# Attention software pipeline: per-operation fractional lags set each engine's issue order, replacing whole-slot stage constants

A Trainium2 kernel in raw Bass, reviewed for correctness before it was run.

## The reference

~~~python
import numpy as np
import jax
import jax.numpy as jnp
def _softmax(x, axis=-1):
    return jax.nn.softmax(x, axis=axis)
def _gelu(x):
    return jax.nn.gelu(x, approximate=True)
def _silu(x):
    return jax.nn.silu(x)
def _sigmoid(x):
    return jax.nn.sigmoid(x)
def _layernorm(x, axis=-1, eps=1e-05):
    m = jnp.mean(x, axis=axis, keepdims=True)
    v = jnp.var(x, axis=axis, keepdims=True)
    return (x - m) / jnp.sqrt(v + eps)
def _scatter_add(tgt, idx, src, axis=0):
    return tgt.at[idx].add(src)
def _segment_sum(src, seg, n):
    return jax.ops.segment_sum(src, seg, n)
kernel_name = 'mk_adj_resnorm_d4_adj_r2_98d737'
def setup_inputs(seed: int=0):
    np.random.seed(seed)
    _w = jnp.asarray
    def _rec_inputs():
        import jax
        import jax.numpy as jnp
        _gk = jax.random.key(seed)
        x = -0.0005207 + 1.001 * jax.random.normal(jax.random.fold_in(_gk, 1), (16, 512, 64), jnp.float32)
        _a = jax.random.bernoulli(jax.random.fold_in(_gk, 2), 0.0078125, (512, 512))
        _a = jnp.logical_or(_a, jnp.swapaxes(_a, -1, -2))
        _a = jnp.logical_or(_a, jnp.eye(512, dtype=bool))
        _af = _a.astype(jnp.float32)
        _af = _af * jax.random.uniform(jax.random.fold_in(_gk, 3), (512, 512), jnp.float32, 0.05, 5.41998)
        adj = _af
        return (x, adj)
    x, adj = _rec_inputs()
    def _L0_gnn_setup():
        import jax, jax.numpy as jnp
        import numpy as np
        B, N, F, L = (4, 4096, 64, 2)
        key = jax.random.key(seed)
        k1, k2, k3 = jax.random.split(key, 3)
        x = jax.random.normal(k1, (B, N, F), dtype=jnp.float32)
        net_params = jax.random.normal(k2, (L * F * F,), dtype=jnp.float32)
        A = jax.random.normal(k3, (N, N), dtype=jnp.float32)
        return {'x': x, 't': 0, 'net_params': net_params, 'A': A}
    _L0_gnn_all = _L0_gnn_setup()
    _L0_gnn_in = {k: v for k, v in _L0_gnn_all.items() if k in ('net_params',)}
    del _L0_gnn_all
    def _L1_gnn_setup():
        import jax, jax.numpy as jnp
        import numpy as np
        NEG_INF = -1e+16
        def gat_layer(x, graph, W, b):
            h = x @ W
            s = jnp.einsum('bnd,bmd->bnm', h, h) * graph
            s = jnp.where(s == 0.0, NEG_INF, s)
            a = jax.nn.softmax(s, axis=2)
            return jnp.einsum('bnm,bmd->bnd', a, h) + b
        key = jax.random.key(seed)
        k1, k2, k3, k4, k5, k6 = jax.random.split(key, 6)
        B, N, C_IN, HID, HEADS, C_OUT = (16, 512, 64, 128, 8, 64)
        flow_x = jax.random.normal(k1, (B, N, C_IN), dtype=jnp.float32)
        graph = jax.random.randint(k2, (N, N), 0, 2).astype(jnp.float32)
        Wh = jax.random.normal(k3, (HEADS, C_IN, HID), dtype=jnp.float32)
        bh = jax.random.normal(k4, (HEADS, HID), dtype=jnp.float32)
        W_out = jax.random.normal(k5, (HID * HEADS, C_OUT), dtype=jnp.float32)
        b_out = jax.random.normal(k6, (C_OUT,), dtype=jnp.float32)
        return {'flow_x': flow_x, 'graph': graph, 'Wh': Wh, 'bh': bh, 'W_out': W_out, 'b_out': b_out}
    _L1_gnn_all = _L1_gnn_setup()
    _L1_gnn_in = {k: v for k, v in _L1_gnn_all.items() if k in ('Wh', 'bh', 'W_out', 'b_out')}
    del _L1_gnn_all
    def _L2_gnn_setup():
        import jax, jax.numpy as jnp
        import numpy as np
        B, N, IN_SIZE, K, OUT = (32, 1024, 64, 2, 64)
        NUM_MATRICES = 2 * K + 1
        key = jax.random.key(seed)
        k1, k2, k3, k4 = jax.random.split(key, 4)
        inputs_and_state = jax.random.normal(k1, (B, N, IN_SIZE), dtype=jnp.float32)
        support0 = jax.random.uniform(k2, (N, N), dtype=jnp.float32) / N
        support1 = jax.random.uniform(k3, (N, N), dtype=jnp.float32) / N
        fan_in, fan_out = (IN_SIZE * NUM_MATRICES, OUT)
        std = 1.414 * np.sqrt(2.0 / (fan_in + fan_out))
        weight = jax.random.normal(k4, (fan_in, fan_out), dtype=jnp.float32) * std
        bias = jnp.zeros((OUT,), dtype=jnp.float32)
        return {'inputs_and_state': inputs_and_state, 'support0': support0, 'support1': support1, 'weight': weight, 'bias': bias}
    _L2_gnn_all = _L2_gnn_setup()
    _L2_gnn_in = {k: v for k, v in _L2_gnn_all.items() if k in ('weight', 'bias')}
    del _L2_gnn_all
    def _L3_gnn_setup():
        import jax, jax.numpy as jnp
        import numpy as np
        B, N, F_IN, F_OUT = (32768, 17, 64, 64)
        key = jax.random.key(seed)
        k1, k2, k3, k4 = jax.random.split(key, 4)
        x = jax.random.normal(k1, (B, N, F_IN), dtype=jnp.float32)
        adj = jax.random.uniform(k2, (N, N), dtype=jnp.float32)
        adj = (adj + adj.T) * 0.5
        weight_self = jax.random.normal(k3, (F_IN, F_OUT), dtype=jnp.float32) * (1.0 / np.sqrt(F_IN))
        weight_neighbor = jax.random.normal(k4, (F_IN, F_OUT), dtype=jnp.float32) * (1.0 / np.sqrt(F_IN))
        bias = jnp.zeros((F_OUT,), dtype=jnp.float32)
        return {'x': x, 'adj': adj, 'weight_self': weight_self, 'weight_neighbor': weight_neighbor, 'bias': bias}
    _L3_gnn_all = _L3_gnn_setup()
    _L3_gnn_in = {k: v for k, v in _L3_gnn_all.items() if k in ('weight_self', 'weight_neighbor', 'bias')}
    del _L3_gnn_all
    return {'x': x, 'adj': adj, 'L0_gnn_net_params': _L0_gnn_in['net_params'], 'L1_gnn_Wh': _L1_gnn_in['Wh'], 'L1_gnn_bh': _L1_gnn_in['bh'], 'L1_gnn_W_out': _L1_gnn_in['W_out'], 'L1_gnn_b_out': _L1_gnn_in['b_out'], 'L2_gnn_weight': _L2_gnn_in['weight'], 'L2_gnn_bias': _L2_gnn_in['bias'], 'L3_gnn_weight_self': _L3_gnn_in['weight_self'], 'L3_gnn_weight_neighbor': _L3_gnn_in['weight_neighbor'], 'L3_gnn_bias': _L3_gnn_in['bias']}
def reference(x, adj, L0_gnn_net_params, L1_gnn_Wh, L1_gnn_bh, L1_gnn_W_out, L1_gnn_b_out, L2_gnn_weight, L2_gnn_bias, L3_gnn_weight_self, L3_gnn_weight_neighbor, L3_gnn_bias):
    import jax
    import jax.numpy as jnp
    def _L0_gnn_ref(x, t, net_params, A):
        import jax, jax.numpy as jnp
        import numpy as np
        B, N, F, L = (4, 4096, 64, 2)
        weights = net_params.reshape(L, F, F)
        z = x.reshape(-1, A.shape[1], F)
        for i in range(L):
            h = jnp.einsum('mn,bnf->bmf', A, z)
            z = jnp.einsum('bmf,fg->bmg', h, weights[i])
            z = jax.nn.relu(z)
        return z
    def _L1_gnn_ref(flow_x, graph, Wh, bh, W_out, b_out):
        import jax, jax.numpy as jnp
        import numpy as np
        NEG_INF = -1e+16
        def gat_layer(x, graph, W, b):
            h = x @ W
            s = jnp.einsum('bnd,bmd->bnm', h, h) * graph
            s = jnp.where(s == 0.0, NEG_INF, s)
            a = jax.nn.softmax(s, axis=2)
            return jnp.einsum('bnm,bmd->bnd', a, h) + b
        heads = jax.vmap(lambda W, b: gat_layer(flow_x, graph, W, b))(Wh, bh)
        H, B, N, D = heads.shape
        cat = jnp.moveaxis(heads, 0, 2).reshape(B, N, H * D)
        x = jax.nn.leaky_relu(cat, negative_slope=0.01)
        out = gat_layer(x, graph, W_out, b_out)
        return jax.nn.leaky_relu(out, negative_slope=0.01)
    def _L2_gnn_ref(inputs_and_state, support0, support1, weight, bias):
        import jax, jax.numpy as jnp
        import numpy as np
        B, N, IN_SIZE, K, OUT = (32, 1024, 64, 2, 64)
        NUM_MATRICES = 2 * K + 1
        x0 = inputs_and_state
        x_stack = [x0]
        for support in (support0, support1):
            x1 = jnp.einsum('ij,bjk->bik', support, x0)
            x_stack.append(x1)
            x_prev, x_curr = (x0, x1)
            for _ in range(2, K + 1):
                x2 = 2.0 * jnp.einsum('ij,bjk->bik', support, x_curr) - x_prev
                x_stack.append(x2)
                x_prev, x_curr = (x_curr, x2)
        x_cat = jnp.concatenate(x_stack, axis=-1)
        out = jnp.einsum('bnf,fo->bno', x_cat, weight) + bias
        return out
    def _L3_gnn_ref(x, adj, weight_self, weight_neighbor, bias):
        import jax, jax.numpy as jnp
        import numpy as np
        B, N, F_IN, F_OUT = (32768, 17, 64, 64)
        out_self = jnp.einsum('bni,io->bno', x, weight_self)
        x_neighbors = jnp.einsum('nm,bmi->bni', adj, x)
        out_neighbors = jnp.einsum('bni,io->bno', x_neighbors, weight_neighbor)
        return out_self + out_neighbors + bias
    x = _layernorm(x + _L0_gnn_ref(x, 0, L0_gnn_net_params, adj), axis=-1)
    x = _layernorm(x + _L1_gnn_ref(x, adj, L1_gnn_Wh, L1_gnn_bh, L1_gnn_W_out, L1_gnn_b_out), axis=-1)
    x = _layernorm(x + _L2_gnn_ref(x, adj, adj, L2_gnn_weight, L2_gnn_bias), axis=-1)
    x = _layernorm(x + _L3_gnn_ref(x, adj, L3_gnn_weight_self, L3_gnn_weight_neighbor, L3_gnn_bias), axis=-1)
    return x
_drawn_inputs = setup_inputs
def setup_inputs(seed=0):
    import zlib
    import numpy as np
    out = dict(_drawn_inputs(seed))
    spreads = {'L2_gnn_bias': (0.0, 0.8), 'L3_gnn_bias': (0.0, 0.8)}
    factors = {'L1_gnn_b_out': 8.0}
    for name, (base, spread) in spreads.items():
        noise = np.random.default_rng([zlib.crc32(name.encode()), seed]).standard_normal(out[name].shape)
        drawn = base * np.exp(spread * noise) if base else spread * noise
        out[name] = jnp.asarray(drawn.astype(out[name].dtype))
    for name, factor in factors.items():
        out[name] = (out[name] * factor).astype(out[name].dtype)
    return out
~~~

## The kernel before

This version passed the check below.

Parts that the change does not touch are left out, as marked.

~~~python
from contextlib import ExitStack
import concourse.bass as bass
from concourse import mybir
ALU = mybir.AluOpType
ACT = mybir.ActivationFunctionType
F32 = mybir.dt.float32
F16 = mybir.dt.float16
BF16 = mybir.dt.bfloat16
AX = mybir.AxisListType.X
P = 128
B = 16
N = 512
F = 64
NB = N // P
H = 8
D = 128
PAIRS = B // 2
COLS = B * F
EPS = 1e-5
SLOPE = 0.01
NEG = -1e16
S_SCALE = 2.0 ** -6
P_SCALE = 2.0 ** 4
H_SCALE = 2.0 ** -3
Q_SCALE = 2.0 ** -4
ARENA = 38912
SEMAPHORES = """
    ld_adj ld_x ld_w ld_b stored
    zeroed consts bd_sum bd_ready wo wd adjx
    at_ps at_hi at_lo wt_ps wt_sb g_ps g_hi g_lo
    xt_ps xt_sb proj_ps q_hi q_done f_done am_ps am_ev xb q1_hi q1_lo
    r_ready mean_sum mean_neg cen sq var_sum var_eps sd rs x_ready
    xd xvh xvl pt_ps u_hi u_lo h2_hi xhh xll
    y_ps y_hi y_lo s_ps s_max s_neg s_exp s_rec s_norm t_ps p_hi p_lo
    av_ps u_sb o_ps bhs c_small c_sb c_hi c_lo h2_ps h2_sb
    pm_cols pm_rows xh2 xl2 xv2h xv2l no_ps g2 lr
"""
L_SCORE = 8
L_EXP = 10
L_NORM = 11
L_TR = 13
U_PREP = 0
U_PROJ = 4
U_AV = 19
U_EVAC = 20
U_OUT = 23
U_CAT = 24
U_SPLIT = 25
U_H2 = 28
U_H2E = 29
TAIL = 32
T_RING = 4
P_RING = 8
V_RING = 8
HEAD_SLOTS = NB * H
def build(nc, x, adj, net, wh, bh, w_out, b_out, w2, b2, w_self, w_nb, b3, out):
    with ExitStack() as ctx:
        def sb(name, shape, dt):
            return ctx.enter_context(nc.sbuf_tensor(name, shape, dt))
        X = sb("X", [P, NB, COLS], F32)
        ADJX = sb("ADJX", [P, NB, N], F32)
        MASK = sb("MASK", [P, NB, N], BF16)
        ATh = sb("ATh", [P, NB, N], F16)
        ATl = sb("ATl", [P, NB, N], F16)
        BD = sb("BD", [P, 7, P], F32)
        ident = sb("ident", [P, P], F32)
        identb = sb("identb", [P, P], BF16)
        IIh = sb("IIh", [P, P], F16)
        II = sb("II", [P, P], F32)
        IIs = sb("IIs", [P, F], F32)
        bout = sb("bout", [P, F], F32)
        bias2 = sb("bias2", [P, F], F32)
        bias3 = sb("bias3", [P, F], F32)
        bhT = sb("bhT", [P, H], F32)
        bhP = sb("bhP", [P, H], F32)
        bhS = sb("bhS", [P, H], F32)
        GS = sb("GS", [P, H, P], F16)
        Wa = sb("Wa", [P, H, D], F16)
        Wb = sb("Wb", [P, H, D], F16)
        WO = sb("WO", [P, H, P], F16)
        stat = sb("stat", [P, 2, 8, B], F32)
        mx = sb("mx", [P, V_RING], F32)
# ... lines 83 to 92 left out
        ADJ = part(NB * N).rearrange("p (i m) -> p i m", i=NB)
        WRAW = part(9 * F).rearrange("p (k f) -> p k f", k=9)
        WH2 = part(H * D).rearrange("p (h d) -> p h d", h=H)
        WT = part(H * P).rearrange("p (h d) -> p h d", h=H)
        WOR = part(H * F).rearrange("p (h d) -> p h d", h=H)
# ... lines 98 to 100 left out
        XT = part(2 * N).rearrange("p (e n) -> p e n", e=2)
        Z = part(NB * COLS).rearrange("p (i c) -> p i c", i=NB)
        F1 = Z
        XB = part(NB * COLS).rearrange("p (i c) -> p i c", i=NB)
        EV = part(2 * COLS).rearrange("p (e c) -> p e c", e=2)
        R = part(2 * COLS).rearrange("p (e c) -> p e c", e=2)
        CEN = part(2 * COLS).rearrange("p (e c) -> p e c", e=2)
        SQ = part(COLS)
        top[0] = 0
        XHH = part(B * N // 2, F16).rearrange("p (b n) -> p b n", b=B)
        G2 = arena[:, 0:NB * COLS].rearrange("p (i c) -> p i c", i=NB)
        XLL = part(B * N // 2, F16).rearrange("p (b n) -> p b n", b=B)
        XV = part(B * N // 2, F16).rearrange("p (b j c) -> p b j c", b=B, j=NB)
        PH = part(N * NB, F16).rearrange("p (e j n) -> p e j n", e=2, j=NB)
        PL = part(N * NB, F16).rearrange("p (e j n) -> p e j n", e=2, j=NB)
        H2h = part(B * N // 2, F16).rearrange("p (b n) -> p b n", b=B)
        H2l = part(B * N // 2, F16).rearrange("p (b n) -> p b n", b=B)
        PR = part(P_RING * N).rearrange("p (r m) -> p r m", r=P_RING)
        TS = part(T_RING * N).rearrange("p (r m) -> p r m", r=T_RING)
        US = part(2 * N).rearrange("p (e n) -> p e n", e=2)
        UA = part(N, F16).rearrange("p (e n) -> p e n", e=2)
        UB = part(N, F16).rearrange("p (e n) -> p e n", e=2)
        CS = part(N)
        C32 = part(N)
        CH = part(N, F16).rearrange("p (e n) -> p e n", e=2)
        CL = part(N, F16).rearrange("p (e n) -> p e n", e=2)
        YS = part(N, F16).rearrange("p (e n) -> p e n", e=2)
        XD = part(N).rearrange("p (i c) -> p i c", i=NB)
        XHH2 = part(N, F16).rearrange("p (e n) -> p e n", e=2)
        XLL2 = part(N, F16).rearrange("p (e n) -> p e n", e=2)
        PS = ctx.enter_context(nc.psum_tensor("PS", [P, 8, N], F32))
        bS = [PS[:, 0, :], PS[:, 1, :]]
        bT = [PS[:, 2, :], PS[:, 3, :]]
        bU, bO, bH, bY = PS[:, 4, :], PS[:, 5, :], PS[:, 6, :], PS[:, 7, :]
        S = {name: ctx.enter_context(nc.semaphore(name)) for name in SEMAPHORES.split()}
        def wait(eng, name, value):
            if isinstance(value, int) and value <= 0:
                return
            eng.wait_ge(S[name], value)
            if eng is nc.gpsimd and not isinstance(value, int):
                eng.nop(nofuse=True)
        block = ctx.enter_context(nc.Block())
        class At:
            def __init__(self, phase, it):
                self.heads = phase == "heads"
                self.it = it
                self.base = HEAD_SLOTS * it if self.heads else 2 * NB * it + HEAD_SLOTS * B
                self.ubase = H * it if self.heads else 2 * it + H * B
            def graph(self, u):
                return self.it + u // H if self.heads else 2 * self.it + u
        def slot(s, at, tile_ops, unit_ops, low, high):
            for op, lag in unit_ops:
                if (s - lag) % NB == 0 and low <= s - lag < high:
                    op(at, (s - lag) // NB)
            for op, lag in tile_ops:
                if low <= s - lag < high:
                    op(at, s - lag)
        def attention(eng, tile_ops, head_ops, out_ops):
            far = 1 << 20
            for s in range(HEAD_SLOTS):
                slot(s, At("heads", 0), tile_ops, head_ops, 0, far)
            with eng.Fori(1, B) as it:
                for s in range(HEAD_SLOTS):
                    slot(s, At("heads", it), tile_ops, head_ops, -far, far)
            for s in range(TAIL):
                slot(s, At("heads", B), tile_ops, head_ops, -far, 0)
                slot(s, At("out", 0), tile_ops, out_ops, 0, far)
            with eng.Fori(TAIL // (2 * NB), B // 2) as it:
                for s in range(2 * NB):
                    slot(s, At("out", it), tile_ops, out_ops, -far, far)
            for s in range(TAIL):
                slot(s, At("out", B // 2), tile_ops, out_ops, -far, 0)
        @block.sync
        def _(sp):
            sp.dma_start(ADJ, adj.rearrange("(i p) m -> p i m", p=P)).then_inc(S["ld_adj"], 16)
            for i in range(NB):
                sp.dma_start(X[:, i, :].rearrange("p (b f) -> p b f", b=B),
                             x.rearrange("b (i p) f -> i p b f", p=P)[i]).then_inc(S["ld_x"], 16)
            for half in (0, 1):
                rows = slice(F * half, F * half + F)
                sp.dma_start(WRAW[rows, 0:2, :], net.rearrange("(l f g) -> f l g", f=F, g=F)).then_inc(S["ld_w"], 16)
                sp.dma_start(WRAW[rows, 2:7, :], w2.rearrange("(k f) o -> f k o", f=F)).then_inc(S["ld_w"], 16)
                sp.dma_start(WRAW[rows, 7, :], w_self).then_inc(S["ld_w"], 16)
                sp.dma_start(WRAW[rows, 8, :], w_nb).then_inc(S["ld_w"], 16)
                sp.dma_start(WH2[rows, :, :], wh.rearrange("h c d -> c h d")).then_inc(S["ld_w"], 16)
            sp.dma_start(WOR, w_out.rearrange("(h d) o -> d h o", d=D)).then_inc(S["ld_w"], 16)
            sp.dma_start(bhT[:, :], bh.rearrange("h d -> d h"), allow_slow_non_contiguous=True).then_inc(S["ld_b"], 16)
            for dst, src in ((bout, b_out), (bias2, b2), (bias3, b3)):
                sp.dma_start(dst[:, :], src.rearrange("(a f) -> a f", a=1).broadcast_to([P, F])).then_inc(S["ld_b"], 16)
            for i in range(NB):
                sp.wait_ge(S["x_ready"], 3 * NB + i + 1)
                sp.dma_start(out.rearrange("b (i p) f -> i p b f", p=P)[i],
                             X[:, i, :].rearrange("p (b f) -> p b f", b=B)).then_inc(S["stored"], 16)
            sp.wait_ge(S["stored"], 16 * NB)
        LD_W = 11 * 16
        LD_B = 4 * 16
        PROJ = [[0], [1], [2, 3, 4], [6, 5]]
        FB = [[6, 7], [0, 1]]
        A_OF_P = [0, 1, 2, 4]
        QSET = [0, 1, 0, 1, 0]
        HALF = COLS // 2
        def cols(p):
            return slice(P * p, P * p + P)
        def halfc(c):
# ... lines 205 to 210 left out
        def _(pool):
# ... lines 212 to 215 left out
            pool.affine_select(out=ident[:, :], in_=ident[:, :], compare_op=ALU.not_equal, fill=1.0,
                               base=0, pattern=[[-1, P]], channel_multiplier=1).then_inc(S["consts"], 1)
            for k, base in enumerate((0, F, -F)):
                pool.wait_ge(S["consts"], 1 + k)
                pool.affine_select(out=II[:, :], in_=II[:, :], compare_op=ALU.not_equal, fill=1.0,
# ... lines 221 to 242 left out
                    pool.tensor_tensor(groups(CEN[:, i % 2, :]), groups(R[:, i % 2, :]),
                                       stat[:, i % 2, 1, :].unsqueeze(2).broadcast_to([P, B, F]), ALU.add)\
                        .then_inc(S["cen"], 1)
            centre(0)
            pool.wait_ge(S["x_ready"], NB)
            def twice(at, u):
                if u % H == 0:
                    b = at.graph(u)
                    wait(pool, "pt_ps", b)
                    wait(pool, "xvl", b)
                    for half in (0, 1):
                        pool.tensor_copy(XD[:, :, F * half:F * half + F],
                                         X[:, :, :].rearrange("p i (b f) -> p b i f", b=B)[:, b]).then_inc(S["xd"], 1)
            def values(at, u):
                if u % H == 0:
                    b = at.graph(u)
                    wait(pool, "xd", 2 * b + 2)
                    pool.tensor_copy(XV[:, b, :, 0:F], XD[:, :, 0:F]).then_inc(S["xvh"], 1)
                    wait(pool, "xvh", b + 1)
                    pool.tensor_tensor(XV[:, b, :, F:P], XD[:, :, 0:F], XV[:, b, :, 0:F], ALU.subtract)\
                        .then_inc(S["xvl"], 1)
            def negate(at, l):
                k = at.base + l
                wait(pool, "s_exp", k - V_RING + 1)
                wait(pool, "s_max", k + 1)
                r = l % V_RING
                pool.tensor_scalar(negm[:, r:r + 1], mx[:, r:r + 1], -1.0, None, ALU.mult).then_inc(S["s_neg"], 1)
            def norm(at, l):
                wait(pool, "s_rec", at.base + l + 1)
                r = l % V_RING
                pool.tensor_scalar(PR[:, l % P_RING, :], PR[:, l % P_RING, :], rinv[:, r:r + 1], P_SCALE,
                                   ALU.mult, ALU.mult).then_inc(S["s_norm"], 1)
            def split_cat(at, u):
                wait(pool, "c_hi", at.ubase + u + 1)
                pool.tensor_tensor(CL[:, u % 2, :], C32, CH[:, u % 2, :], ALU.subtract).then_inc(S["c_lo"], 1)
            attention(pool, [(norm, L_NORM), (negate, L_SCORE)],
                      [(twice, U_PREP), (values, U_PREP + 2), (split_cat, U_SPLIT)], [])
            centre(1)
            for s, bias in ((2, bias2), (3, bias3)):
                pool.wait_ge(S["ld_b"], LD_B)
                pool.wait_ge(S["x_ready"], NB * s)
                for i in range(NB):
                    pool.tensor_tensor(groups(XB[:, i, :]), groups(X[:, i, :]),
                                       bias[:, :].unsqueeze(1).broadcast_to([P, B, F]), ALU.add).then_inc(S["xb"], 1)
                centre(s)
        @block.scalar
        def _(act):
            for j in range(NB):
                act.wait_ge(S["at_ps"], j + 1)
                act.activation(ATh[:, j, :], PS[:, j, :], ACT.Copy).then_inc(S["at_hi"], 1)
            for q in range(2):
                act.wait_ge(S["wt_ps"], q + 1)
                act.activation(WT[:, 4 * q:4 * q + 4, :], blocks(4 + q), ACT.Copy).then_inc(S["wt_sb"], 1)
            for q in range(2):
                act.wait_ge(S["g_ps"], q + 1)
                act.activation(GS[:, 4 * q:4 * q + 4, :], blocks(6 + q), ACT.Copy, scale=S_SCALE).then_inc(S["g_hi"], 1)
            def p_stage(s):
                def take_xt(p):
                    n = PAIRS * s + p
                    act.wait_ge(S["xt_ps"], n + 1)
                    wait(act, "proj_ps", n - 1)
                    act.activation(XT[:, n % 2, :], PS[:, 2 + n % 2, :], ACT.Copy).then_inc(S["xt_sb"], 1)
                take_xt(0)
                for p in range(PAIRS):
                    n = PAIRS * s + p
                    if p + 1 < PAIRS:
                        take_xt(p + 1)
                    act.wait_ge(S["proj_ps"], n + 1)
                    act.activation(Qh[:, QSET[A_OF_P[s]], :, cols(p)], blocks(4 + n % 2), ACT.Copy).then_inc(S["q_hi"], 1)
# ... lines 312 to 331 left out
                for c in (0, 1):
                    act.wait_ge(S["am_ps"], 8 + 2 * i + c + 1)
                    act.activation(EV[:, i % 2, halfc(c)], PS[:, c, :], ACT.Relu, scale=1.0 / Q_SCALE).then_inc(S["am_ev"], 1)
            spread(0, relu_out)
            act.wait_ge(S["ld_b"], LD_B)
            act.activation(bhS[:, :], bhT[:, :], ACT.Copy, scale=SLOPE * P_SCALE).then_inc(S["bhs"], 1)
            act.activation(bhP[:, :], bhT[:, :], ACT.Copy, scale=P_SCALE).then_inc(S["bhs"], 1)
            act.wait_ge(S["bhs"], 2)
            def columns_high(at, u):
                if u % H == 0:
                    b = at.graph(u)
                    wait(act, "pt_ps", b + 1)
                    act.activation(XHH[:, b, :], bO, ACT.Copy).then_inc(S["xhh"], 1)
            def exps(at, l):
                k = at.base + l
                wait(act, "t_ps", k - P_RING + 1)
                wait(act, "s_rec", k - V_RING + 1)
                wait(act, "s_neg", k + 1)
                r = l % V_RING
                act.activation(PR[:, l % P_RING, :], TS[:, l % T_RING, :], ACT.Exp, bias=negm[:, r:r + 1],
                               accum_out=rsum[:, r:r + 1]).then_inc(S["s_exp"], 1)
            def probs_high(at, l):
                k = at.base + l
                u, i = l // NB, l % NB
                wait(act, "av_ps", at.ubase + u - 1)
                wait(act, "t_ps", k + 1)
                act.activation(PH[:, u % 2, :, P * i:P * i + P], blocks(2 + l % 2), ACT.Copy).then_inc(S["p_hi"], 1)
            def left_high(at, u):
                g = at.ubase + u
                wait(act, "s_ps", at.base + NB * (u - 1))
                wait(act, "y_ps", g + 1)
                act.activation(YS[:, u % 2, :], bY, ACT.Copy).then_inc(S["y_hi"], 1)
            def take_u(at, u):
                g = at.ubase + u
                wait(act, "o_ps", g - 1)
                wait(act, "av_ps", g + 1)
                act.activation(UA[:, u % 2, :], bU, ACT.Copy).then_inc(S["u_hi"], 1)
            def cat_small(at, u):
                g = at.ubase + u
                h = u % H
                wait(act, "c_sb", g)
                wait(act, "o_ps", g + 1)
                act.activation(CS, bO, ACT.Identity, bias=bhS[:, h:h + 1], scale=SLOPE).then_inc(S["c_small"], 1)
            def cat_high(at, u):
                g = at.ubase + u
                wait(act, "h2_ps", g - 1)
                wait(act, "c_sb", g + 1)
                act.activation(CH[:, u % 2, :], C32, ACT.Copy).then_inc(S["c_hi"], 1)
            def keep_h2(at, u):
                if u % H == H - 1:
                    b = at.graph(u)
                    wait(act, "h2_ps", at.ubase + u + 1)
                    act.activation(H2h[:, b, :], bH, ACT.Copy, scale=H_SCALE / P_SCALE).then_inc(S["h2_hi"], 1)
            def h2_high(at, u):
                b = at.graph(u)
                wait(act, "s_ps", at.base + NB * (u - 1))
                wait(act, "pm_cols", b + 1)
                act.activation(YS[:, u % 2, :], bY, ACT.Copy).then_inc(S["y_hi"], 1)
                act.activation(XHH2[:, u % 2, :], bY, ACT.Copy).then_inc(S["xh2"], 1)
            def h2_rows_high(at, u):
                b = at.graph(u)
                wait(act, "av_ps", H * b + H)
                wait(act, "pm_rows", b + 1)
                act.activation(XV[:, b, :, 0:F], blocks(7)[:, :, 0:F], ACT.Copy).then_inc(S["xv2h"], 1)
            attention(act, [(probs_high, L_TR), (exps, L_EXP)],
                      [(columns_high, U_PREP + 1), (left_high, U_PROJ + 1), (take_u, U_EVAC), (cat_small, U_CAT), (cat_high, U_SPLIT), (keep_h2, U_H2E)],
                      [(h2_high, U_PROJ + 2), (h2_rows_high, U_PROJ + 4)])
            spread(1, lambda i: None)
            p_stage(2)
            for i in range(NB):
                act.wait_ge(S["am_ev"], 16 + 2 * i + 2)
                act.activation(Qh[:, 1, i, :], F1[:, i, :], ACT.Copy, scale=Q_SCALE).then_inc(S["q1_hi"], 1)
            spread(2, lambda i: None)
            p_stage(3)
            spread(3, lambda i: None)
        @block.vector
        def _(dve):
            dve.wait_ge(S["ld_adj"], 16)
            dve.tensor_scalar(MASK[:, :, :], ADJ, 0.0, NEG * S_SCALE, ALU.is_equal, ALU.mult).then_inc(S["adjx"], 1)
            dve.scalar_tensor_tensor(ADJX[:, :, :], ADJ, 0.0, ADJ, ALU.is_equal, ALU.add).then_inc(S["adjx"], 1)
            dve.wait_ge(S["adjx"], 2)
            dve.tensor_scalar(ADJX[:, :, :], ADJX[:, :, :], 1.0 / S_SCALE, None, ALU.mult).then_inc(S["adjx"], 1)
            dve.wait_ge(S["ld_w"], LD_W)
            dve.wait_ge(S["zeroed"], 3)
            dve.tensor_tensor(tmpw[:, 0, :], WRAW[:, 4, :], WRAW[:, 6, :], ALU.add).then_inc(S["bd_sum"], 1)
            dve.tensor_tensor(tmpw[:, 1, :], WRAW[:, 3, :], WRAW[:, 5, :], ALU.add).then_inc(S["bd_sum"], 1)
            dve.wait_ge(S["bd_sum"], 2)
            for half in (0, 1):
                r = slice(F * half, F * half + F)
                for k, src, scale in ((0, WRAW[r, 0, :], Q_SCALE), (1, WRAW[r, 1, :], Q_SCALE),
                                      (2, tmpw[r, 0, :], 2.0 * Q_SCALE), (3, tmpw[r, 1, :], 1.0),
                                      (5, WRAW[r, 7, :], 1.0), (6, WRAW[r, 8, :], Q_SCALE)):
                    dve.tensor_scalar(BD[r, k, r], src, scale, None, ALU.mult).then_inc(S["bd_ready"], 1)
                dve.tensor_tensor(BD[r, 4, r], WRAW[r, 2, :], tmpw[r, 0, :], ALU.subtract).then_inc(S["bd_ready"], 1)
            for j in range(NB):
                dve.wait_ge(S["at_hi"], j + 1)
                dve.tensor_tensor(ATl[:, j, :], PS[:, j, :], ATh[:, j, :], ALU.subtract).then_inc(S["at_lo"], 1)
            for q in range(2):
                dve.wait_ge(S["g_hi"], q + 1)
# ... lines 431 to 446 left out
            def norm_rows(ln, before):
                for i in range(NB + 1):
# ... lines 449 to 455 left out
                    if i:
                        n = NB * ln + i - 1
                        e = (i - 1) % 2
                        st = lambda k: stat[:, e, k, :]
                        dve.wait_ge(S["sq"], n + 1)
                        dve.reduce_sum(st(2), groups(SQ), AX).then_inc(S["var_sum"], 1)
# ... lines 462 to 477 left out
                dve.wait_ge(S["am_ev"], 8 + 2 * i + 2)
                dve.tensor_tensor(R[:, i % 2, :], EV[:, i % 2, :], X[:, i, :], ALU.add).then_inc(S["r_ready"], 1)
            norm_rows(0, l0_sum)
            def columns_low(at, u):
                if u % H == 0:
                    b = at.graph(u)
                    wait(dve, "xhh", b + 1)
                    dve.tensor_tensor(XLL[:, b, :], bO, XHH[:, b, :], ALU.subtract).then_inc(S["xll"], 1)
            def scale_max(at, l):
                k = at.base + l
                wait(dve, "s_exp", k - T_RING + 1)
                wait(dve, "s_neg", k - V_RING + 1)
                wait(dve, "s_ps", k + 1)
                dve.nop(nofuse=True)
                r = l % V_RING
                dve.tensor_tensor_reduce(out=TS[:, l % T_RING, :], in0=bS[l % 2], in1=ADJX[:, l % NB, :],
                                         scale=1.0, scalar=-3.0e38, op0=ALU.mult, op1=ALU.max,
                                         accum_out=mx[:, r:r + 1]).then_inc(S["s_max"], 1)
            def recip(at, l):
                k = at.base + l
                wait(dve, "s_norm", k - V_RING + 1)
                wait(dve, "s_exp", k + 1)
                r = l % V_RING
                dve.reciprocal(rinv[:, r:r + 1], rsum[:, r:r + 1]).then_inc(S["s_rec"], 1)
            def probs_low(at, l):
                u, i = l // NB, l % NB
                wait(dve, "p_hi", at.base + l + 1)
                dve.tensor_tensor(PL[:, u % 2, :, P * i:P * i + P], blocks(2 + l % 2),
                                  PH[:, u % 2, :, P * i:P * i + P], ALU.subtract).then_inc(S["p_lo"], 1)
            def left_low(at, u):
                wait(dve, "y_hi", at.ubase + u + 1)
                dve.tensor_tensor(YS[F:P, u % 2, :], bY[F:P], YS[F:P, u % 2, :], ALU.subtract).then_inc(S["y_lo"], 1)
            def take_u(at, u):
                g = at.ubase + u
                wait(dve, "o_ps", g - 1)
                wait(dve, "u_hi", g + 1)
                dve.tensor_tensor(UB[0:F, u % 2, :], bU[0:F], UA[0:F, u % 2, :], ALU.subtract).then_inc(S["u_lo"], 1)
                dve.tensor_copy(UB[F:P, u % 2, :], UA[0:F, u % 2, :]).then_inc(S["u_sb"], 1)
            def keep_h2(at, u):
                if u % H == H - 1:
                    b = at.graph(u)
                    wait(dve, "h2_hi", b + 1)
                    dve.scalar_tensor_tensor(H2l[:, b, :], bH, H_SCALE / P_SCALE, H2h[:, b, :],
                                             ALU.mult, ALU.subtract).then_inc(S["h2_sb"], 1)
            def take_out_u(at, u):
                wait(dve, "no_ps", at.graph(u) - 1)
                wait(dve, "av_ps", at.ubase + u + 1)
                dve.tensor_copy(US[:, u % 2, :], bU).then_inc(S["u_sb"], 1)
            def cat(at, u):
                g = at.ubase + u
                h = u % H
                wait(dve, "c_lo", g)
                wait(dve, "c_small", g + 1)
                dve.scalar_tensor_tensor(C32, bO, bhP[:, h:h + 1], CS, ALU.add, ALU.max).then_inc(S["c_sb"], 1)
            def h2_low(at, u):
                b = at.graph(u)
                wait(dve, "xh2", b + 1)
                left_low(at, u)
                dve.tensor_tensor(XLL2[:, u % 2, :], bY, XHH2[:, u % 2, :], ALU.subtract).then_inc(S["xl2"], 1)
            def h2_rows_low(at, u):
                b = at.graph(u)
                wait(dve, "xv2h", b + 1)
                dve.tensor_tensor(XV[:, b, :, F:P], blocks(7)[:, :, F:P], XV[:, b, :, 0:F],
                                  ALU.subtract).then_inc(S["xv2l"], 1)
            def take_out(at, u):
                b = at.graph(u)
                wait(dve, "no_ps", b + 1)
                dve.tensor_tensor(G2.rearrange("p i (b f) -> p b i f", b=B)[:, b],
                                  bO[:, 0:NB * F].rearrange("p (i f) -> p i f", i=NB),
                                  bout[:, :].unsqueeze(1).broadcast_to([P, NB, F]), ALU.add).then_inc(S["g2"], 1)
            attention(dve, [(scale_max, L_SCORE), (recip, L_NORM), (probs_low, L_TR)],
                      [(columns_low, U_PREP + 2), (left_low, U_PROJ + 2), (take_u, U_EVAC), (cat, U_CAT),
                       (keep_h2, U_H2E)],
                      [(h2_low, U_PROJ + 2), (h2_rows_low, U_PROJ + 4), (take_out_u, U_EVAC), (take_out, U_CAT)])
            def l1_sum(i):
                dve.scalar_tensor_tensor(EV[:, i % 2, :], G2[:, i, :], SLOPE, G2[:, i, :], ALU.mult, ALU.max)\
                    .then_inc(S["lr"], 1)
                dve.wait_ge(S["lr"], i + 1)
                dve.tensor_tensor(R[:, i % 2, :], EV[:, i % 2, :], X[:, i, :], ALU.add).then_inc(S["r_ready"], 1)
            dve.wait_ge(S["ld_b"], LD_B)
            dve.wait_ge(S["g2"], B)
            norm_rows(1, l1_sum)
            p_stage(2)
            for i in range(NB):
                for c in (0, 1):
                    dve.wait_ge(S["am_ps"], 16 + 2 * i + c + 1)
                    dve.scalar_tensor_tensor(F1[:, i, halfc(c)], PS[:, c, :], 1.0 / Q_SCALE, F1[:, i, halfc(c)],
                                             ALU.mult, ALU.add).then_inc(S["am_ev"], 1)
                if i:
                    dve.wait_ge(S["q1_hi"], i)
                    dve.scalar_tensor_tensor(Ql[:, 1, i - 1, :], F1[:, i - 1, :], Q_SCALE, Qh[:, 1, i - 1, :],
                                             ALU.mult, ALU.subtract).then_inc(S["q1_lo"], 1)
            dve.wait_ge(S["q1_hi"], NB)
            dve.scalar_tensor_tensor(Ql[:, 1, NB - 1, :], F1[:, NB - 1, :], Q_SCALE, Qh[:, 1, NB - 1, :],
                                     ALU.mult, ALU.subtract).then_inc(S["q1_lo"], 1)
            def sum_of(a):
                def sum_rows(i):
                    for c in (0, 1):
                        dve.wait_ge(S["am_ps"], 8 * a + 2 * i + c + 1)
                        ins = dve.scalar_tensor_tensor(R[:, i % 2, halfc(c)], PS[:, c, :], 1.0 / Q_SCALE,
                                                       XB[:, i, halfc(c)], ALU.mult, ALU.add)
                        ins.then_inc(S["am_ev"], 1)
                    dve.wait_ge(S["am_ev"], 8 * a + 2 * i + 2)
                    dve.engine_nop().then_inc(S["r_ready"], 1)
                return sum_rows
            norm_rows(2, sum_of(3))
# ... lines 584 to 586 left out
        def _(pe):
# ... lines 588 to 607 left out
            def p_stage(s):
# ... lines 609 to 616 left out
                for p in range(PAIRS):
# ... lines 618 to 621 left out
                    wait(pe, "q_done", n - 1)
                    for k, w in enumerate(PROJ[s]):
                        bank = 4 + n % 2 if k == 0 else FB[k - 1][n % 2]
                        for i in range(NB):
# ... lines 626 to 628 left out
            def a_stage(a):
                q = QSET[a]
                def rows(i, m, first):
                    for c in (0, 1):
                        if not first:
                            pe.wait_ge(S["am_ev"], m + c - 1)
                        for k in range(3 * NB):
# ... lines 636 to 655 left out
            pe.wait_ge(S["adjx"], 3)
            def columns(at, u):
                if u % H == 0:
                    b = at.graph(u)
# ... lines 660 to 663 left out
                    last.then_inc(S["pt_ps"], 1)
            def scores(at, l):
                k = at.base + l
                u, i = l // NB, l % NB
                if at.heads:
                    wait(pe, "y_lo", at.ubase + u + 1)
                    hi, lo = XHH[:, at.graph(u), :], XLL[:, at.graph(u), :]
# ... lines 671 to 677 left out
                pe.matmul(bS[l % 2], YS[:, u % 2, P * i:P * i + P], lo, start=False, stop=True)\
                    .then_inc(S["s_ps"], 1)
            def turn_probs(at, l):
                k = at.base + l
                wait(pe, "p_lo", k - 1)
# ... lines 683 to 685 left out
                last.then_inc(S["t_ps"], 1)
            def left_proj(at, u):
                g = at.ubase + u
                wait(pe, "y_lo", g)
                wait(pe, "xll", at.graph(u) + 1)
                pe.matmul(bY, GS[:, u % H, :], XHH[:, at.graph(u), :], start=True, stop=False)
                pe.matmul(bY, GS[:, u % H, :], XLL[:, at.graph(u), :], start=False, stop=True).then_inc(S["y_ps"], 1)
            def times_values(at, u):
                g = at.ubase + u
                wait(pe, "u_sb", g)
                wait(pe, "xvl" if at.heads else "xv2l", at.graph(u) + 1)
                wait(pe, "p_lo", at.base + NB * u + NB)
                for j in range(NB):
# ... lines 699 to 701 left out
                last.then_inc(S["av_ps"], 1)
            def head_out(at, u):
                g = at.ubase + u
                wait(pe, "c_sb", g)
                if u == -5 and at.it is not B:
                    wait(pe, "xll", at.graph(u) + 2)
                wait(pe, "u_sb", g + 1)
                pe.matmul(bO, Wa[:, u % H, :], UA[:, u % 2, :], start=True, stop=False)
                pe.matmul(bO, Wb[:, u % H, :], UB[:, u % 2, :], start=False, stop=True).then_inc(S["o_ps"], 1)
            def add_h2(at, u):
                h = u % H
                if h == 0:
                    wait(pe, "h2_sb", at.graph(u))
                wait(pe, "c_lo", at.ubase + u + 1)
                pe.matmul(bH, WO[:, h, :], CH[:, u % 2, :], start=(h == 0), stop=False)
                pe.matmul(bH, WO[:, h, :], CL[:, u % 2, :], start=False, stop=(h == H - 1)).then_inc(S["h2_ps"], 1)
            def sum_h2(at, u):
                b = at.graph(u)
                wait(pe, "h2_sb", b + 1)
                wait(pe, "y_lo", H * B)
                wait(pe, "xv2l", b)
                pe.matmul(bY, IIh[:, :], H2h[:, b, :], start=True, stop=False)
                pe.matmul(bY, IIh[:, :], H2l[:, b, :], start=False, stop=True).then_inc(S["pm_cols"], 1)
            def sum_h2_rows(at, u):
                b = at.graph(u)
                wait(pe, "xl2", b + 1)
                for i in range(NB):
                    pe.matmul(blocks(7)[:, i, :], H2h[:, b, P * i:P * i + P], IIh[:, :], start=True, stop=False)
                    last = pe.matmul(blocks(7)[:, i, :], H2l[:, b, P * i:P * i + P], IIh[:, :],
                                     start=False, stop=True)
                last.then_inc(S["pm_rows"], 1)
            def rows_out(at, u):
                b = at.graph(u)
                wait(pe, "c_sb", H * B)
                wait(pe, "g2", b)
                wait(pe, "u_sb", at.ubase + u + 1)
                for i in range(NB):
                    last = pe.matmul(bO[:, F * i:F * i + F], US[:, u % 2, P * i:P * i + P], IIs[:, :],
                                     start=True, stop=True)
                last.then_inc(S["no_ps"], 1)
            attention(pe, [(scores, L_SCORE), (turn_probs, L_TR)],
                      [(columns, U_PREP + 1), (left_proj, U_PROJ), (times_values, U_AV), (head_out, U_OUT), (add_h2, U_H2)],
                      [(sum_h2, U_PROJ + 1), (sum_h2_rows, U_PROJ + 3), (times_values, U_AV), (rows_out, U_OUT)])
            pe.wait_ge(S["x_ready"], 2 * NB)
            p_stage(2)
            pe.wait_ge(S["q_done"], 3 * PAIRS)
            a_stage(2)
            pe.wait_ge(S["q1_lo"], NB)
            a_stage(3)
            pe.wait_ge(S["x_ready"], 3 * NB)
            p_stage(3)
            pe.wait_ge(S["q_done"], 4 * PAIRS)
            a_stage(4)
_INS = ["x", "adj", "L0_gnn_net_params", "L1_gnn_Wh", "L1_gnn_bh", "L1_gnn_W_out", "L1_gnn_b_out",
        "L2_gnn_weight", "L2_gnn_bias", "L3_gnn_weight_self", "L3_gnn_weight_neighbor", "L3_gnn_bias"]
def kernel(**inputs):
    import numpy as _np
    import concourse.bacc as _bacc
    from concourse import mybir as _mybir
    from concourse.bass_utils import run_bass_kernel_spmd as _run
    nc = _bacc.Bacc("TRN2", target_bir_lowering=False, num_devices=1)
    arrays, args = {}, []
    for name in _INS:
        a = _np.ascontiguousarray(inputs[name])
        arrays[f"in_{name}_dram"] = a
        args.append(nc.dram_tensor(f"in_{name}_dram", a.shape, _mybir.dt.from_np(a.dtype), kind="ExternalInput").ap())
    args.append(nc.dram_tensor("out_0_dram", (B, N, F), _mybir.dt.float32, kind="ExternalOutput").ap())
    build(nc, *args)
    r = _run(nc, [arrays], core_ids=[0])
    return r.results[0]["out_0_dram"]
~~~

## The change

The change replaces the shared integer stage constants with one `LAG` entry per operation. The integer part picks the slot and the fraction picks the operation's place among the others that its engine issues in that slot. `slot` now collects the turns of all bodies in a slot and issues them sorted by fraction, so tile and unit work interleave more finely, also where the head phase drains into the output phase. The arithmetic, buffers and semaphore values stay as they were. The aim is to shorten stalls on TensorE, ScalarE and VectorE.

~~~diff
--- before.py
+++ after.py
@@ -34,21 +34,24 @@
     y_ps y_hi y_lo s_ps s_max s_neg s_exp s_rec s_norm t_ps p_hi p_lo
     av_ps u_sb o_ps bhs c_small c_sb c_hi c_lo h2_ps h2_sb
     pm_cols pm_rows xh2 xl2 xv2h xv2l no_ps g2 lr
 """
-L_SCORE = 8
-L_EXP = 10
-L_NORM = 11
-L_TR = 13
-U_PREP = 0
-U_PROJ = 4
-U_AV = 19
-U_EVAC = 20
-U_OUT = 23
-U_CAT = 24
-U_SPLIT = 25
-U_H2 = 28
-U_H2E = 29
+LAG = {
+    "scores": 7.5, "turn_probs": 13.8,
+    "left_proj": 5.1, "times_values": 20.3, "head_out": 22.4, "add_h2": 30.1,
+    "columns": 1.9,
+    "exps": 9.3, "probs_high": 13.0,
+    "left_high": 4.7, "u_high": 19.8, "cat_small": 21.6, "cat_high": 24.0,
+    "columns_high": 1.5, "keep_high": 30.2,
+    "scale_max": 7.4, "recip": 10.3, "probs_low": 14.1,
+    "left_low": 5.8, "u_low": 20.5, "cat": 23.8,
+    "columns_low": 3.0, "keep_low": 30.9,
+    "negate": 8.0, "norm": 10.7,
+    "cat_low": 24.05, "twice": 0.0, "values": 2.0,
+    "sum_h2": 5.1, "sum_h2_rows": 7.1, "rows_out": 22.4,
+    "h2_high": 5.7, "h2_rows_high": 8.1,
+    "h2_low": 6.0, "h2_rows_low": 8.2, "take_u": 20.5, "take_out": 23.8,
+}
 TAIL = 32
 T_RING = 4
 P_RING = 8
 V_RING = 8
@@ -147,30 +150,33 @@
                 self.base = HEAD_SLOTS * it if self.heads else 2 * NB * it + HEAD_SLOTS * B
                 self.ubase = H * it if self.heads else 2 * it + H * B
             def graph(self, u):
                 return self.it + u // H if self.heads else 2 * self.it + u
-        def slot(s, at, tile_ops, unit_ops, low, high):
-            for op, lag in unit_ops:
-                if (s - lag) % NB == 0 and low <= s - lag < high:
-                    op(at, (s - lag) // NB)
-            for op, lag in tile_ops:
-                if low <= s - lag < high:
-                    op(at, s - lag)
+        def slot(s, bodies):
+            turns = []
+            for n, (at, tile_ops, unit_ops, low, high) in enumerate(bodies):
+                for ops, every in ((tile_ops, 1), (unit_ops, NB)):
+                    for op, name in ops:
+                        first = s - int(LAG[name])
+                        if first % every == 0 and low <= first < high:
+                            turns.append((LAG[name] % 1, n, len(turns), op, at, first // every))
+            for *_, op, at, index in sorted(turns, key=lambda t: t[:3]):
+                op(at, index)
         def attention(eng, tile_ops, head_ops, out_ops):
             far = 1 << 20
             for s in range(HEAD_SLOTS):
-                slot(s, At("heads", 0), tile_ops, head_ops, 0, far)
+                slot(s, [(At("heads", 0), tile_ops, head_ops, 0, far)])
             with eng.Fori(1, B) as it:
                 for s in range(HEAD_SLOTS):
-                    slot(s, At("heads", it), tile_ops, head_ops, -far, far)
+                    slot(s, [(At("heads", it), tile_ops, head_ops, -far, far)])
             for s in range(TAIL):
-                slot(s, At("heads", B), tile_ops, head_ops, -far, 0)
-                slot(s, At("out", 0), tile_ops, out_ops, 0, far)
+                slot(s, [(At("heads", B), tile_ops, head_ops, -far, 0),
+                         (At("out", 0), tile_ops, out_ops, 0, far)])
             with eng.Fori(TAIL // (2 * NB), B // 2) as it:
                 for s in range(2 * NB):
-                    slot(s, At("out", it), tile_ops, out_ops, -far, far)
+                    slot(s, [(At("out", it), tile_ops, out_ops, -far, far)])
             for s in range(TAIL):
-                slot(s, At("out", B // 2), tile_ops, out_ops, -far, 0)
+                slot(s, [(At("out", B // 2), tile_ops, out_ops, -far, 0)])
         @block.sync
         def _(sp):
             sp.dma_start(ADJ, adj.rearrange("(i p) m -> p i m", p=P)).then_inc(S["ld_adj"], 16)
             for i in range(NB):
@@ -271,13 +277,13 @@
                 wait(pool, "s_rec", at.base + l + 1)
                 r = l % V_RING
                 pool.tensor_scalar(PR[:, l % P_RING, :], PR[:, l % P_RING, :], rinv[:, r:r + 1], P_SCALE,
                                    ALU.mult, ALU.mult).then_inc(S["s_norm"], 1)
-            def split_cat(at, u):
+            def cat_low(at, u):
                 wait(pool, "c_hi", at.ubase + u + 1)
                 pool.tensor_tensor(CL[:, u % 2, :], C32, CH[:, u % 2, :], ALU.subtract).then_inc(S["c_lo"], 1)
-            attention(pool, [(norm, L_NORM), (negate, L_SCORE)],
-                      [(twice, U_PREP), (values, U_PREP + 2), (split_cat, U_SPLIT)], [])
+            attention(pool, [(norm, "norm"), (negate, "negate")],
+                      [(twice, "twice"), (values, "values"), (cat_low, "cat_low")], [])
             centre(1)
             for s, bias in ((2, bias2), (3, bias3)):
                 pool.wait_ge(S["ld_b"], LD_B)
                 pool.wait_ge(S["x_ready"], NB * s)
@@ -360,9 +366,9 @@
                 g = at.ubase + u
                 wait(act, "s_ps", at.base + NB * (u - 1))
                 wait(act, "y_ps", g + 1)
                 act.activation(YS[:, u % 2, :], bY, ACT.Copy).then_inc(S["y_hi"], 1)
-            def take_u(at, u):
+            def u_high(at, u):
                 g = at.ubase + u
                 wait(act, "o_ps", g - 1)
                 wait(act, "av_ps", g + 1)
                 act.activation(UA[:, u % 2, :], bU, ACT.Copy).then_inc(S["u_hi"], 1)
@@ -376,9 +382,9 @@
                 g = at.ubase + u
                 wait(act, "h2_ps", g - 1)
                 wait(act, "c_sb", g + 1)
                 act.activation(CH[:, u % 2, :], C32, ACT.Copy).then_inc(S["c_hi"], 1)
-            def keep_h2(at, u):
+            def keep_high(at, u):
                 if u % H == H - 1:
                     b = at.graph(u)
                     wait(act, "h2_ps", at.ubase + u + 1)
                     act.activation(H2h[:, b, :], bH, ACT.Copy, scale=H_SCALE / P_SCALE).then_inc(S["h2_hi"], 1)
@@ -392,11 +398,12 @@
                 b = at.graph(u)
                 wait(act, "av_ps", H * b + H)
                 wait(act, "pm_rows", b + 1)
                 act.activation(XV[:, b, :, 0:F], blocks(7)[:, :, 0:F], ACT.Copy).then_inc(S["xv2h"], 1)
-            attention(act, [(probs_high, L_TR), (exps, L_EXP)],
-                      [(columns_high, U_PREP + 1), (left_high, U_PROJ + 1), (take_u, U_EVAC), (cat_small, U_CAT), (cat_high, U_SPLIT), (keep_h2, U_H2E)],
-                      [(h2_high, U_PROJ + 2), (h2_rows_high, U_PROJ + 4)])
+            attention(act, [(probs_high, "probs_high"), (exps, "exps")],
+                      [(columns_high, "columns_high"), (left_high, "left_high"), (u_high, "u_high"),
+                       (cat_small, "cat_small"), (cat_high, "cat_high"), (keep_high, "keep_high")],
+                      [(h2_high, "h2_high"), (h2_rows_high, "h2_rows_high")])
             spread(1, lambda i: None)
             p_stage(2)
             for i in range(NB):
                 act.wait_ge(S["am_ev"], 16 + 2 * i + 2)
@@ -506,21 +513,21 @@
                                   PH[:, u % 2, :, P * i:P * i + P], ALU.subtract).then_inc(S["p_lo"], 1)
             def left_low(at, u):
                 wait(dve, "y_hi", at.ubase + u + 1)
                 dve.tensor_tensor(YS[F:P, u % 2, :], bY[F:P], YS[F:P, u % 2, :], ALU.subtract).then_inc(S["y_lo"], 1)
-            def take_u(at, u):
+            def u_low(at, u):
                 g = at.ubase + u
                 wait(dve, "o_ps", g - 1)
                 wait(dve, "u_hi", g + 1)
                 dve.tensor_tensor(UB[0:F, u % 2, :], bU[0:F], UA[0:F, u % 2, :], ALU.subtract).then_inc(S["u_lo"], 1)
                 dve.tensor_copy(UB[F:P, u % 2, :], UA[0:F, u % 2, :]).then_inc(S["u_sb"], 1)
-            def keep_h2(at, u):
+            def keep_low(at, u):
                 if u % H == H - 1:
                     b = at.graph(u)
                     wait(dve, "h2_hi", b + 1)
                     dve.scalar_tensor_tensor(H2l[:, b, :], bH, H_SCALE / P_SCALE, H2h[:, b, :],
                                              ALU.mult, ALU.subtract).then_inc(S["h2_sb"], 1)
-            def take_out_u(at, u):
+            def take_u(at, u):
                 wait(dve, "no_ps", at.graph(u) - 1)
                 wait(dve, "av_ps", at.ubase + u + 1)
                 dve.tensor_copy(US[:, u % 2, :], bU).then_inc(S["u_sb"], 1)
             def cat(at, u):
@@ -544,12 +551,13 @@
                 wait(dve, "no_ps", b + 1)
                 dve.tensor_tensor(G2.rearrange("p i (b f) -> p b i f", b=B)[:, b],
                                   bO[:, 0:NB * F].rearrange("p (i f) -> p i f", i=NB),
                                   bout[:, :].unsqueeze(1).broadcast_to([P, NB, F]), ALU.add).then_inc(S["g2"], 1)
-            attention(dve, [(scale_max, L_SCORE), (recip, L_NORM), (probs_low, L_TR)],
-                      [(columns_low, U_PREP + 2), (left_low, U_PROJ + 2), (take_u, U_EVAC), (cat, U_CAT),
-                       (keep_h2, U_H2E)],
-                      [(h2_low, U_PROJ + 2), (h2_rows_low, U_PROJ + 4), (take_out_u, U_EVAC), (take_out, U_CAT)])
+            attention(dve, [(scale_max, "scale_max"), (recip, "recip"), (probs_low, "probs_low")],
+                      [(columns_low, "columns_low"), (left_low, "left_low"), (u_low, "u_low"), (cat, "cat"),
+                       (keep_low, "keep_low")],
+                      [(h2_low, "h2_low"), (h2_rows_low, "h2_rows_low"), (take_u, "take_u"),
+                       (take_out, "take_out")])
             def l1_sum(i):
                 dve.scalar_tensor_tensor(EV[:, i % 2, :], G2[:, i, :], SLOPE, G2[:, i, :], ALU.mult, ALU.max)\
                     .then_inc(S["lr"], 1)
                 dve.wait_ge(S["lr"], i + 1)
@@ -738,11 +746,13 @@
                 for i in range(NB):
                     last = pe.matmul(bO[:, F * i:F * i + F], US[:, u % 2, P * i:P * i + P], IIs[:, :],
                                      start=True, stop=True)
                 last.then_inc(S["no_ps"], 1)
-            attention(pe, [(scores, L_SCORE), (turn_probs, L_TR)],
-                      [(columns, U_PREP + 1), (left_proj, U_PROJ), (times_values, U_AV), (head_out, U_OUT), (add_h2, U_H2)],
-                      [(sum_h2, U_PROJ + 1), (sum_h2_rows, U_PROJ + 3), (times_values, U_AV), (rows_out, U_OUT)])
+            attention(pe, [(scores, "scores"), (turn_probs, "turn_probs")],
+                      [(columns, "columns"), (left_proj, "left_proj"), (times_values, "times_values"),
+                       (head_out, "head_out"), (add_h2, "add_h2")],
+                      [(sum_h2, "sum_h2"), (sum_h2_rows, "sum_h2_rows"), (times_values, "times_values"),
+                       (rows_out, "rows_out")])
             pe.wait_ge(S["x_ready"], 2 * NB)
             p_stage(2)
             pe.wait_ge(S["q_done"], 3 * PAIRS)
             a_stage(2)
~~~

## The check

The check is the build for the chip, then a run in the instruction-level simulator with its race detector on. The run must end, and the outputs must be finite and agree with the reference within bounds. The ways it can end:

A. it passes
B. a data race: two accesses to the same memory (SBUF, PSUM or DRAM) that nothing orders, a PSUM bank conflict among them
C. a semaphore race: a wait that different increments can meet, or an increment or clear that is not ordered with a wait and can change what the wait sees
D. deadlock or hang: instructions wait on each other for ever, whether the build finds the cycle, the simulator stops, or the run times out
E. NaN or inf turns up in an output or on the way
F. wrong values: finite, but they differ from the reference by more than the check allows
G. a read of memory that was never written or still holds another tile's data, or an access out of bounds
H. the build refuses the kernel: no space, an operand or instruction that the hardware rules do not allow, or a check of the builder such as low-precision accumulation
I. the chip stops the program with an error

## The review, before the run

No operand or semaphore count changes, apart from renames. What changes is the order in which each engine issues its operations. By the Trainium skill's architecture overview, each engine runs its own instruction stream and meets the others only through semaphores. A blocked `wait_ge` therefore holds everything behind it, and each wait must be checked against the new order.

**Slot arithmetic.** The largest lag is 30, so `TAIL = 32` drains every operation, and no index skips or repeats. Negative `u` and `l` keep ring parity because `base` and `ubase` are multiples of the ring sizes. The sort key `t[:3]` is unique and leaves the operation out, so operations are never compared. Safe.

**Rings TS, PR, mx, negm, rsum, rinv.** Each writer waits on its last reader, for example `wait(dve, "s_exp", k - T_RING + 1)` and `wait(act, "t_ps", k - P_RING + 1)`. These waits do not depend on lag. Safe.

**bY, bU, bH, bT, and UA/UB/CS/C32/CH/CL.** The waits are by count, such as `wait(pe, "y_lo", g)`, `wait(pe, "u_sb", g)`, `wait(dve, "c_lo", g)` and `wait(act, "h2_ps", g - 1)`. Retiming cannot turn them into races. Several ScalarE lags sit below their producer's (`left_high` 4.7 against `left_proj` 5.1, `u_high` 19.8 against `times_values` 20.3). Shifting the whole ScalarE stream by about one slot makes those edges point forward, so they only stall.

**Output phase.** `sum_h2` 5.1, `h2_high` 5.7, `h2_low` 6.0, `sum_h2_rows` 7.1, `h2_rows_high` 8.1, `h2_rows_low` 8.2, then the next `sum_h2` at 9.1. The edges are consistent, and `bO` is guarded by `c_sb` and `g2`.

**bO in the head loop: least trust.** Bank 5 holds both the transposed columns of a new graph and each head's output. PE's `columns` fills it, and `columns_high` and then `columns_low` read it. The next `head_out` is guarded by a line tied to one index: `if u == -5 and at.it is not B: wait(pe, "xll", at.graph(u) + 2)`. With `u = -5`, `graph(u)` is `it - 1`, so it needs `xll >= it + 1`. Only `columns_low` of graph `it`, in this same iteration, supplies that.

- Before: `columns_low` was at lag 2, and `head_out` with `u = -5` came at slot 3 (23 - 20). VectorE needed only scores of slot 1 or earlier to reach `columns_low`. PE issued those before slot 3.
- After: `"head_out": 22.4` puts `u = -5` in slot 2 at .4. `"columns_low": 3.0` puts `u = 0` in slot 3.

In PE's slot 2 the order is `add_h2` (.1, u = -7), `head_out(-5)` (.4), `scores(-5)` (.5), `turn_probs(-11)` (.8).

In VectorE's slot 2 the order is `probs_low(-12)` (.1), `recip(-8)` (.3), `scale_max(-5)` (.4). `columns_low(0)` follows at slot 3.

For `it = 1`, `base = 32`:

- PE at `head_out(-5)` needs `xll >= 2`. Only graph 0 has been done, so `xll = 1`.
- VectorE cannot pass `scale_max(-5)`, where `k = 27` and `wait(dve, "s_ps", k + 1)` needs 28.
- PE's last issued score is `l = -6`, `k = 26`, so `s_ps` stops at 27. `scores(-5)` stands behind the blocked `head_out`.
- `columns_low(0)`, the only source of the second `xll`, stands behind the blocked `scale_max`.

The cycle is `head_out(-5)` → `scores(-5)` → `scale_max(-5)` → `columns_low(0)` → `head_out(-5)`. No per-engine shift removes it. `scale_max` after `scores` needs VectorE at +0.1 or later, while `columns_low` before `head_out` needs -0.6 or earlier.

**Can `columns_low` run elsewhere?** It acts only when `u % H == 0`. Each 32-slot body reaches that once, at slot 3, so it cannot.

**Could something fail sooner?** Iteration 0 uses `low = 0`, so `u = -5` never arises there. `head_out(0)` comes long after `columns_low(0)`, because `left_proj` waits on `xll`. No unordered pair was found in iteration 0, whose waits are by count. The omitted wait lines in `columns` cannot break the cycle. The relative order of `head_out(-6)`, `columns` and `head_out(-5)` on PE is unchanged.

**Numerics and layouts.** Untouched.

A 3%, B 2%, C 1%, D 91%, E 0.5%, F 1%, G 0.5%, H 0.5%, I 0.5%.

Forecast: D

## The result

The version deadlocked.

~~~text
DeadlockException: Deadlock detected!
simulate(): machine quiescent with 6 timeline(s) still parked — deadlock:
  core 0 I-1446: parked on SemWait { wait: SyncWait { sync_type: semaphore, id: 164, ant_name: Some("o_ps"), wait_mode: sem_ge_reg, wait_value: None, wait_reg: Some("Activation_tmp_1419") }, receive_overhead_ns: 8 }
  core 0 I-1449: parked on DeviceAcquire { device: Engine { engine: Activation, component: WAIT_STAGE }, role: OTHER, parts: DeviceParts { mask: 65535, mode: 0 } }
  core 0 I-3024: parked on SemWait { wait: SyncWait { sync_type: semaphore, id: 153, ant_name: Some("s_ps"), wait_mode: sem_ge_reg, wait_value: None, wait_reg: Some("DVE_tmp_3021") }, receive_overhead_ns: 11 }
  core 0 I-351: parked on SemWait { wait: SyncWait { sync_type: semaphore, id: 154, ant_name: Some("s_max"), wait_mode: sem_ge_reg, wait_value: None, wait_reg: Some("Pool_tmp_348") }, receive_overhead_ns: 8 }
  core 0 I-5472: parked on SemWait { wait: SyncWait { sync_type: semaphore, id: 149, ant_name: Some("xll"), wait_mode: sem_ge_reg, wait_value: None, wait_reg: Some("PE_tmp_5468") }, receive_overhead_ns: 12 }
  core 0 I-73: parked on SemWait { wait: SyncWait { sync_type: semaphore, id: 140, ant_name: Some("x_ready"), wait_mode: sem_ge_imm, wait_value: Some(13), wait_reg: None }, receive_overhead_ns: 0 }
  Core 0: DVE waits for PE, PE waits for DVE.
  The program has branches, so an instruction said to be still to come may never run.
  Core 0: DVE is stuck at I-3024 (EventSemaphore, just before kernel.py:500): s_ps (Sem153) is 27 and must be >= 28. PE I-5420 (Matmult, kernel.py:686) adds 1 on each pass of its loop, and PE is stuck in that loop at I-5472; 78 more instructions would add to it.
  Core 0: PE is stuck at I-5472 (RegisterAlu, just before kernel.py:717): xll (Sem149) is 1 and must be >= 2. DVE I-3029 (TensorTensor, kernel.py:492) would add 1, but comes 5 instructions after I-3024, where DVE is stuck.
  Core 0: SP is stuck at I-73 (DMACopy, kernel.py:198): x_ready (Sem140) is 4 and must be >= 13. DVE I-4274 (TensorTensor, kernel.py:480) would add 1, but comes 774 instructions after I-3024, where DVE is stuck; 11 more instructions would add to it.
  Core 0: ACT is stuck at I-1446 (Activation, kernel.py:380): o_ps (Sem164) is 3 and must be >= 4. PE I-5475 (Matmult, kernel.py:718) would add 1, but comes 2 instructions after I-5472, where PE is stuck; 12 more instructions would add to it.
[cut]
~~~

## The repair

A later version passed the same check. Against the failing version:

~~~diff
--- before.py
+++ after.py
@@ -32,25 +32,25 @@
     r_ready mean_sum mean_neg cen sq var_sum var_eps sd rs x_ready
     xd xvh xvl pt_ps u_hi u_lo h2_hi xhh xll
     y_ps y_hi y_lo s_ps s_max s_neg s_exp s_rec s_norm t_ps p_hi p_lo
     av_ps u_sb o_ps bhs c_small c_sb c_hi c_lo h2_ps h2_sb
     pm_cols pm_rows xh2 xl2 xv2h xv2l no_ps g2 lr
 """
 LAG = {
     "scores": 7.5, "turn_probs": 13.8,
     "left_proj": 5.1, "times_values": 20.3, "head_out": 22.4, "add_h2": 30.1,
-    "columns": 1.9,
+    "columns": 1.0,
     "exps": 9.3, "probs_high": 13.0,
     "left_high": 4.7, "u_high": 19.8, "cat_small": 21.6, "cat_high": 24.0,
-    "columns_high": 1.5, "keep_high": 30.2,
+    "columns_high": 1.2, "keep_high": 30.2,
     "scale_max": 7.4, "recip": 10.3, "probs_low": 14.1,
     "left_low": 5.8, "u_low": 20.5, "cat": 23.8,
-    "columns_low": 3.0, "keep_low": 30.9,
+    "columns_low": 2.0, "keep_low": 30.9,
     "negate": 8.0, "norm": 10.7,
     "cat_low": 24.05, "twice": 0.0, "values": 2.0,
     "sum_h2": 5.1, "sum_h2_rows": 7.1, "rows_out": 22.4,
     "h2_high": 5.7, "h2_rows_high": 8.1,
     "h2_low": 6.0, "h2_rows_low": 8.2, "take_u": 20.5, "take_out": 23.8,
 }
 TAIL = 32
 T_RING = 4
 P_RING = 8
~~~

## Why

The fault is the pair `"head_out": 22.4` and `"columns_low": 3.0` in `LAG`, taken together with a guard that the change leaves alone in `head_out`:

`if u == -5 and at.it is not B:` / `wait(pe, "xll", at.graph(u) + 2)`

The guard protects `bO`, which holds a new graph's transposed columns until `columns_low` has read them. With `u = -5`, `graph(u)` is `it - 1`, so PE needs `xll >= it + 1`. Only `columns_low` with `u = 0` of the same trip supplies that.

Code order for the first loop trip, `it = 1`, where `base = 32`:

- PE, slot 2: `add_h2(-7)` (.1), then `head_out(-5)` (.4), then `scores(-5)` (.5).
- VectorE, slot 2: `scale_max(-5)` (.4). `columns_low(0)` comes only in slot 3.

PE stops in `head_out(-5)`: `xll` is 1 from graph 0, and 2 is needed. `scores(-5)` stands behind it. VectorE stops in `scale_max(-5)`: `k = 27`, so it needs `s_ps >= 28`, while the last score issued, `l = -6`, left 27. `columns_low(0)` stands behind that wait. Each engine holds, further down its own stream, the increment that the other needs.

The tool reports the same numbers: "s_ps (Sem153) is 27 and must be >= 28" and "xll (Sem149) is 1 and must be >= 2". It adds that the VectorE instruction which would raise `xll` "comes 5 instructions after I-3024, where DVE is stuck".

ScalarE's stop, "o_ps (Sem164) is 3 and must be >= 4", is `cat_small(-5)`: `g = 8 - 5 = 3`. It follows from PE's stop. SP's wait on `x_ready` and Pool's on `s_max` also follow.

The version before did not close this cycle. `head_out(-5)` fell in slot 3 (23 - 20), and `columns_low(0)` in slot 2, where unit operations were issued ahead of tile operations.

In the repair, `"columns_low": 2.0` removes the fault. VectorE now issues `columns_low(0)` at slot 2 (.0), ahead of `scale_max(-5)` at .4. The last score it needs first is `l = -6`, which PE issues at slot 1 (.5), ahead of `head_out(-5)`. The guard stays and its wait can now be met, so this cures the order rather than silencing the check.

`"columns": 1.0` and `"columns_high": 1.2` move the feeders of `columns_low` earlier inside slot 1. They were not what blocked the failing run. ScalarE had stopped at `cat_small(-5)`, slot 1 (.6), and `columns_high(0)` stands before that at .5.

By the visible waits, moving `columns_low` alone breaks this cycle, and the other two moves give its inputs more slack. That smaller edit is not run. Some lines of `columns`, `scores` and `turn_probs` are left out, so the evidence does not settle whether all three moves are needed.

## On a chip

Yes: the two waits are ordinary semaphore waits in the code, and each increment stands behind the other engine's blocked wait, so the chip would hang too. The Trainium skill's page on debugging hangs lists an unsatisfiable set of semaphore waits as a cause of kernel hangs; no chip run is shown.

## The review in hindsight

The forecast was right, and it named the cycle that the tool printed. The deciding step was to list PE and VectorE operations of slot 2 in issue order by the fractions of `LAG`, and to work out the guard: "With `u = -5`, `graph(u)` is `it - 1`, so it needs `xll >= it + 1`." Putting `it = 1` into both waits gave 2 against 1 for `xll` and 28 against 27 for `s_ps`, the values in the report.

The test that "No per-engine shift removes it" separated this edge from the ScalarE lags that merely look early. VectorE would have to run at +0.1 or later and at -0.6 or earlier at once. With the repair's `columns_low` at 2.0, the same two bounds become +0.1 and +0.4, and they can both hold.

The VectorE list for slot 2 leaves out the `keep_low` turn at .9. With `u = -7`, `u % H` is 1, so it issues nothing and the result is unaffected. No real flaw was found.

## What to carry to other kernels

When a change reorders the work of hand-synchronised engines, unchanged semaphore counts do not show that it is safe. For each wait, find the increment that meets it in the other engine's new order, and list what now stands ahead of that increment. Look first at guards written for one particular trip or index, such as `u == -5`, since they can rest on an order that the retiming alters. A lag that looks too early need not be a fault: check whether one shift of the whole engine satisfies all its edges together with those of the other engines. Where two edges demand shifts that contradict each other, suspect a cycle and confirm it by writing out both engines' issue orders, since a contradiction alone does not prove that some operation stands in the way.
